# A change to a kernel

A Trainium2 kernel in raw Bass. Each change is traced through the code before it is run; then its result is given, and at the end why.

## The inputs

The reference program's inputs, by name, type and shape:

~~~text
x: float32 [6250, 256]
src: int32 [106250]
dst: int32 [106250]
edge_attr_64: float32 [106250, 64]
L0_gnn_W: float32 [256, 256]
L0_gnn_A: float32 [1, 576]
L1_gnn_W_in: float32 [256, 256]
L1_gnn_b_in: float32 [256]
L1_gnn_W_agg: float32 [3, 256, 256]
L1_gnn_W_self: float32 [3, 256, 256]
L1_gnn_b_hid: float32 [3, 256]
L1_gnn_W_out: float32 [256, 256]
L1_gnn_b_out: float32 [256]
L2_gnn_W_f: float32 [128, 256]
L2_gnn_W_b: float32 [128, 256]
L2_gnn_bias_param: float32 [256]
L3_gnn_W: float32 [256, 256]
~~~

## The kernel

This version passes the check below. Parts that the changes do not touch are left out, as marked.

~~~python
import concourse.bass as bass
from concourse import mybir
from contextlib import ExitStack
FP32 = mybir.dt.float32
I32 = mybir.dt.int32
BF16 = mybir.dt.bfloat16
ALU = mybir.AluOpType
ACT = mybir.ActivationFunctionType
AX = mybir.AxisListType
P = 128
N_NODES = 6250
N_EDGES = 106250
F = 256
E_DIM = 64
NT = -(-N_NODES // P)
NPAD = NT * P
LAST = N_NODES - (NT - 1) * P
J = 8
GE = P * J
NG = -(-N_EDGES // GE)
S = NG * J
EPAD = NG * GE
TAIL = N_EDGES - (NG - 1) * GE
PAD_NODE = NPAD - 1
BIG = 2.0 ** 126
H = F // 2
W0 = F + 4
C_ONE, C_SRC = F, F + 1
EPS = 1e-5
ALPHA = 0.2
def copy(eng, out, in_):
# ... lines 32 to 37 stand in the diff
    def __call__(self, ins):
        self.n += 1
        ins.then_inc(self.sem, 1)
        self.eng.wait_ge(self.sem, self.base + self.n)
class Kernel:
    def __init__(self, nc, ctx, ins, out):
        self.nc, self.ctx, self.ins, self.out = nc, ctx, ins, out
        self.scopes = {}
        sb, dram = self.sb, self.dram
        self.rec_by_dst = dram("rec_by_dst", [EPAD, 2], I32)
        self.rec_by_src = dram("rec_by_src", [EPAD, 2], I32)
        self.key_row = dram("key_row", [EPAD], I32)
        self.tab_z = dram("tab_z", [NPAD, W0], FP32)
        self.tab_h = [dram(f"tab_h{k}", [NPAD, 3 * F], BF16) for k in range(3)]
        self.tab_fb = [dram(f"tab_{k}", [NPAD, 3 * H], BF16) for k in ("f", "b")]
        self.tab_g = dram("tab_g", [NPAD, 3 * F], BF16)
        self.bounds = sb("bounds", [1, 2, 2, NG], I32)
        self.ident = sb("ident", [P, P], FP32)
        self.ones = sb("ones", [P, P], FP32)
        self.before = sb("before", [P, P], FP32)
        self.col = sb("col", [P, P], FP32)
        self.node_id = sb("node_id", [P, NT], FP32)
        self.tile_no = sb("tile_no", [P, NT], FP32)
        self.neg_base = sb("neg_base", [P, NT], FP32)
    def sb(self, name, shape, dt):
        return self.ctx.enter_context(self.nc.sbuf_tensor(name, shape, dt))
    def ps(self, name, shape, dt):
        return self.ctx.enter_context(self.nc.psum_tensor(name, shape, dt))
    def sem(self, scope, name):
        if scope not in self.scopes:
            self.scopes[scope] = handles = []
            scope.callback(self.nc.all_engine_barrier)
            scope.callback(self.nc.clear_and_free_semaphores, handles)
        self.scopes[scope].append(self.nc.alloc_semaphore(name))
        return self.scopes[scope][-1]
    def dram(self, name, shape, dt):
        return self.nc.dram_tensor(name, shape, dt, kind="Internal").ap()
    def constants(self):
        nc = self.nc
        with ExitStack() as c:
# ... lines 78 to 81 left out
            iot = c.enter_context(nc.sbuf_tensor("iot", [P, P], I32))
            iob = c.enter_context(nc.sbuf_tensor("iob", [P, NT], I32))
            ion = c.enter_context(nc.sbuf_tensor("ion", [P, NT], I32))
            block = c.enter_context(nc.Block())
# ... lines 86 to 100 left out
            def _(dve):
                dve.wait_ge(ids_made, 3)
                dve.tensor_copy(self.col[:, :], iot[:, :]).then_inc(cast, 1)
# ... lines 104 to 107 left out
    def edges(self):
        nc = self.nc
        src, dst = self.ins["src"], self.ins["dst"]
# ... lines 111 to 115 left out
        with ExitStack() as c:
            def sb(name, shape, dt):
                return c.enter_context(nc.sbuf_tensor(name, shape, dt))
            def sem(name):
                return self.sem(c, name)
# ... lines 121 to 133 left out
            at = sb("at", [P, 2, J, E_DIM], FP32)
            prod = sb("prod", [P, J, E_DIM], FP32)
            pc = c.enter_context(nc.psum_tensor("pc", [P, 2, 256], FP32))
# ... lines 137 to 139 left out
            attr_free, steps, tile_steps, attr_steps = sem("attr_free"), sem("steps"), sem("tile_steps"), sem("attr_steps")
            block = c.enter_context(nc.Block())
            n_loads = 2 * (3 if rest else 2)
            @block.sync
            def _(sp):
                sp.wait_ge(padded, 1)
                for w, a in enumerate((src, dst)):
# ... lines 147 to 159 left out
                with sp.Fori(0, (NG - 2) // 2) as i:
                    for q in range(2):
                        sp.wait_ge(attr_free, i * 2 + (q + 1))
                        sp.dma_start(at[:, q, :, :].rearrange("p j d -> p (j d)"),
                                     attr_full[bass.ds(i * 2 + q, 1), :, :].rearrange("g p x -> (g p) x")
                                     ).then_inc(attr_in[q], 16)
                sp.wait_ge(attr_free, NG - 1)
                sp.dma_start(at[:, 0, :, :].rearrange("p j d -> p (j d)"), attr_full[NG - 2, :, :]).then_inc(attr_in[0], 16)
                sp.wait_ge(attr_free, NG)
                sp.wait_ge(padded, 2)
                sp.dma_start(at[0:whole, 1, :, :],
                             attr[first:first + whole * J, :].rearrange("(p j) d -> p j d", j=J)).then_inc(attr_in[1], 16)
                if rest:
                    sp.dma_start(at[whole:whole + 1, 1, 0:rest, :],
# ... lines 174 to 177 left out
            def _(dve):
                dve.memset(ids[:, :, NG - 1, :], PAD_NODE).then_inc(padded, 1)
                dve.sem_inc(attr_free, 2)
# ... lines 181 to 183 left out
                step = Chain(dve, steps)
# ... lines 185 to 189 left out
                with dve.Fori(0, NT) as b:
                    dve.tensor_scalar(is_b[:, :], tile_f[:, :], self.tile_no[:, bass.ds(b, 1)], 0.0,
                                      ALU.is_equal, ALU.add, accum_out=counts[:, bass.ds(b, 1)]).then_inc(tile_steps, 1)
# ... lines 193 to 195 left out
                step(dve.tensor_tensor_scan(upto[:, :], ones_s[:, 0:NT], total[:, :], 0.0, ALU.mult, ALU.add))
                step(dve.tensor_tensor(start[:, :], upto[:, :], total[:, :], ALU.subtract))
                step(dve.tensor_tensor(start[:, :], start[:, :], pc[:, 0, 0:NT], ALU.add))
                step(dve.tensor_scalar(start[:, :], start[:, :], 1.0, None, ALU.subtract))
                with dve.Fori(0, NT) as b:
                    tstep = Chain(dve, tile_steps, b * 4 + NT)
                    tile_no = self.tile_no[:, bass.ds(b, 1)]
                    tstep(dve.tensor_scalar(is_b[:, :], tile_f[:, :], tile_no, None, ALU.is_equal))
                    tstep(dve.tensor_tensor_scan(run[:, :], ones_s[:, :], is_b[:, :], start[:, bass.ds(b, 1)],
                                                 ALU.mult, ALU.add))
                    tstep(dve.tensor_tensor(here[:, :], is_b[:, :], run[:, :], ALU.mult))
                    tstep(dve.tensor_tensor(place_f[:, :], place_f[:, :], here[:, :], ALU.add))
                step(dve.tensor_copy(place[:, :], place_f[:, :]))
                dve.wait_ge(consts, 16)
                def logits(g, q, wait, base):
                    dve.wait_ge(attr_in[q], wait)
                    astep = Chain(dve, attr_steps, base)
                    astep(dve.tensor_tensor(prod[:, :, :], at[:, q, :, :],
                                            a_e[:, None, :].to_broadcast([P, J, E_DIM]), ALU.mult))
                    dve.sem_inc(attr_free, 1)
                    astep(dve.tensor_reduce(logit_e[:, bass.ds(g, 1), :].rearrange("p g j -> p (g j)"),
                                            prod[:, :, :], AX.X, ALU.add))
                with dve.Fori(0, (NG - 2) // 2) as i:
# ... lines 219 to 221 left out
                dve.memset(at[:, 1, :, :], 0.0).then_inc(padded, 1)
# ... lines 223 to 228 left out
    def ranges(self, order):
        nc = self.nc
        rec_dram = (self.rec_by_dst, self.rec_by_src)[order]
        with ExitStack() as c:
            def sb(name, shape, dt):
                return c.enter_context(nc.sbuf_tensor(f"{name}{order}", shape, dt))
            def sem(name):
                return self.sem(c, f"{name}{order}")
# ... lines 237 to 241 left out
            pT = c.enter_context(nc.psum_tensor(f"rg_pT{order}", [P, 2, P], FP32))
            pR = c.enter_context(nc.psum_tensor(f"rg_pR{order}", [1, 2, P], FP32))
            got, steps, turned, found = sem("rg_got"), sem("rg_steps"), sem("rg_turned"), sem("rg_found")
            block = c.enter_context(nc.Block())
# ... lines 246 to 250 left out
            def _(dve):
                step = Chain(dve, steps)
                dve.wait_ge(got, 16)
                step(dve.tensor_copy(key[:, :, :], rec[:, :, :, 1 - order]))
                step(dve.tensor_reduce(ext[:, 0, :], key[:, :, :], AX.X, ALU.min))
                step(dve.tensor_reduce(ext[:, 1, :], key[:, :, :], AX.X, ALU.max))
                dve.wait_ge(turned, 1)
                step(dve.tensor_reduce(ext_t[:, 0:1], pT[0:NG, 0, :], AX.X, ALU.min))
                step(dve.tensor_reduce(ext_t[:, 1:2], pT[0:NG, 1, :], AX.X, ALU.max))
                step(dve.tensor_scalar(ext_t[:, 1:2], ext_t[:, 1:2], float(P), None, ALU.add))
                dve.wait_ge(turned, 2)
                step(dve.tensor_copy(ext_i[:, :, :], pR[:, :, 0:NG]))
                shift = P.bit_length() - 1
                dve.tensor_scalar(self.bounds[0:1, order, :, :], ext_i[:, :, :], shift, None,
                                  ALU.logical_shift_right).then_inc(found, 1)
                dve.wait_ge(found, 1)
            @block.tensor
            def _(pe):
                pe.wait_ge(steps, 3)
                nc.tensor.transpose(pT[0:NG, 0, :], ext[:, 0, :], self.ident[:, :])
                nc.tensor.transpose(pT[0:NG, 1, :], ext[:, 1, :], self.ident[:, :]).then_inc(turned, 1)
                pe.wait_ge(steps, 6)
                nc.tensor.transpose(pR[:, 0, 0:NG], ext_t[:, 0:1], self.ident[0:NG, 0:NG])
                nc.tensor.transpose(pR[:, 1, 0:NG], ext_t[:, 1:2], self.ident[0:NG, 0:NG]).then_inc(turned, 1)
    def aggregate(self, name, order, table, width, acc, at, zero, count=None):
        nc = self.nc
        rec_dram = (self.rec_by_dst, self.rec_by_src)[order]
        recs = rec_dram.rearrange("(g p j) c -> g p (j c)", p=P, j=J)
        R, GS = 4, 2
        tw = table.shape[1]
        with ExitStack() as c:
            def sb(nm, shape, dt):
                return c.enter_context(nc.sbuf_tensor(f"{name}_{nm}", shape, dt))
            def sem(nm):
                return self.sem(c, f"{name}_{nm}")
# ... lines 286 to 301 stand in the diff
                with sp.Fori(0, NG // R) as i:
                    for s in range(R):
                        sp.wait_ge(rec_free, i * R + (s + 1))
                        sp.dma_start(rec[:, s, :, :].rearrange("p j c -> p (j c)"),
                                     recs[bass.ds(i * R + s, 1), :, :].rearrange("g p x -> (g p) x")).then_inc(rec_in[s], 16)
            @block.gpsimd
            def _(pool):
                with pool.Fori(0, NG // R) as i:
                    for s in range(R):
                        q = s % GS
                        pool.wait_ge(rec_in[s], i * 16 + 16)
                        pool.wait_ge(rows_free, i * R + (s + 1))
                        pool.sem_inc(pool_turns, 1)
                        for j in range(J):
                            pool.indirect_dma_start(
                                out=rows[:, q, j, :], out_offset=None, in_=table,
                                in_offset=bass.IndirectOffsetOnAxis(ap=rec[:, s, j, order:order + 1], axis=0),
# ... lines 319 to 334 stand in the diff
                        g = i * R + s
                        lo = dve.value_load(self.bounds[0:1, order, 0, bass.ds(g, 1)], min_val=0, max_val=NT - 1)
# ... lines 337 to 362 stand in the diff
                        g = i * R + s
                        lo = pe.value_load(self.bounds[0:1, order, 0, bass.ds(g, 1)], min_val=0, max_val=NT - 1)
                        hi = pe.value_load(self.bounds[0:1, order, 1, bass.ds(g, 1)], min_val=1, max_val=NT)
                        pe.wait_ge(rows_in[q], (i * (R // GS) + (s // GS + 1)) * (16 * J))
# ... lines 367 to 384 stand in the diff
        table, rec_all, place, logit_e = self.tab_z, self.rec, self.place, self.logit_e
        recs = self.rec_by_dst.rearrange("(g p j) c -> g p (j c)", p=P, j=J)
        R, GS = 4, 2
        with ExitStack() as c:
            def sb(nm, shape, dt):
                return c.enter_context(nc.sbuf_tensor(f"at_{nm}", shape, dt))
            def ps(nm, shape):
                return c.enter_context(nc.psum_tensor(f"at_{nm}", shape, FP32))
            def sem(nm):
                return self.sem(c, f"at_{nm}")
            rec = sb("rec", [P, R, J, 2], I32)
            keys = sb("keys", [P, GS, GE], I32)
            rows = sb("rows", [P, GS, J, W0], FP32)
            moved = sb("moved", [P, GS, J, 2], I32)
            target = sb("target", [P, GS, J], I32)
            u = sb("u", [P, J], FP32)
            pen = sb("pen", [P, J, P], FP32)
            enters = sb("enters", [P, J, P], FP32)
            junk = sb("junk", [P, J, P], FP32)
            hot_w = sb("hot_w", [P, J, P], FP32)
            umax = sb("umax", [P, NT], FP32)
            mrun = sb("mrun", [P, NT], FP32)
            tmax = sb("tmax", [P, 1], FP32)
            lin = sb("lin", [P, 1], FP32)
            adm = sb("adm", [P, 2], FP32)
            fell = sb("fell", [P, 1], FP32)
            keep = sb("keep", [P, 1], FP32)
            joined = sb("joined", [P, 1], FP32)
            lg = sb("lg", [P, J], FP32)
            lr = sb("lr", [P, J], FP32)
            w = sb("w", [P, J], FP32)
            krel = sb("krel", [P, J], FP32)
            u_on_nodes = ps("u_on_nodes", [P, J, P])
            looked = ps("looked", [P, J, 64])
            sums = ps("sums", [P, 512])
# ... lines 420 to 423 left out
            rec_free, rows_free, keys_free = sem("rec_free"), sem("rows_free"), sem("keys_free")
            copied, zeroed, steps, u_ready, ub_ready = sem("copied"), sem("zeroed"), sem("steps"), sem("u_ready"), sem("ub_ready")
            pen_ready, enters_ready, adm_ready, looked_up = sem("pen_ready"), sem("enters_ready"), sem("adm_ready"), sem("looked_up")
            fell_ready, keep_ready, arg_ready, w_ready = sem("fell_ready"), sem("keep_ready"), sem("arg_ready"), sem("w_ready")
            hot_ready, sums_ready = sem("hot_ready"), sem("sums_ready")
            pool_turns, pe_turns, act_turns = sem("pool_turns"), sem("pe_turns"), sem("act_turns")
            block = c.enter_context(nc.Block())
            K = 15
            def limits(eng, g):
                return (eng.value_load(self.bounds[0:1, 0, 0, bass.ds(g, 1)], min_val=0, max_val=NT - 1),
                        eng.value_load(self.bounds[0:1, 0, 1, bass.ds(g, 1)], min_val=1, max_val=NT))
            @block.sync
            def _(sp):
                with sp.Fori(0, NG // R) as i:
                    for s in range(R):
                        q = s % GS
                        sp.wait_ge(rec_free, i * R + (s + 1))
                        sp.dma_start(rec[:, s, :, :].rearrange("p j c -> p (j c)"),
                                     recs[bass.ds(i * R + s, 1), :, :].rearrange("g p x -> (g p) x")).then_inc(rec_in[s], 16)
                        sp.wait_ge(keys_free, i * R + (s + 1))
                        sp.dma_start(keys[:, q, :],
                                     self.key_row.rearrange("(g e) -> g e", e=GE)[bass.ds(i * R + s, 1), :]
                                     .to_broadcast([P, GE])).then_inc(keys_in[q], 16)
            @block.gpsimd
            def _(pool):
                def scatter(g, q, reused):
                    if reused is not None:
                        pool.wait_ge(sent[q], reused)
                    pool.tensor_copy(moved[:, q, :, :], rec_all[:, bass.ds(g, 1), :, :].rearrange("p g j c -> p (g j) c")
                                     ).then_inc(copied, 1)
                    pool.tensor_copy(target[:, q, :], place[:, bass.ds(g * J, J)]).then_inc(copied, 1)
                    pool.wait_ge(copied, g * 2 + 2)
                    pool.sem_inc(pool_turns, 1)
                    for j in range(J):
                        pool.indirect_dma_start(
                            out=self.rec_by_src, in_=moved[:, q, j, :], in_offset=None,
                            out_offset=bass.IndirectOffsetOnAxis(ap=target[:, q, j:j + 1], axis=0),
                        ).then_inc(sent[q], 16)
                def gather(g, s, q, rec_at):
                    pool.wait_ge(rec_in[s], rec_at)
                    pool.wait_ge(rows_free, g + 1)
                    pool.sem_inc(pool_turns, 1)
                    for j in range(J):
                        pool.indirect_dma_start(
                            out=rows[:, q, j, :], out_offset=None, in_=table,
                            in_offset=bass.IndirectOffsetOnAxis(ap=rec[:, s, j, 0:1], axis=0),
# ... lines 470 to 473 left out
                with pool.Fori(1, NG // R) as i:
# ... lines 475 to 480 left out
            def _(dve):
                dve.memset(acc[:, :, :], 0.0).then_inc(zeroed, 1)
                dve.memset(umax[:, :], -BIG).then_inc(zeroed, 1)
                dve.memset(mrun[:, :], -BIG).then_inc(zeroed, 1)
                dve.memset(degree[:, :], 0.0).then_inc(zeroed, 1)
                dve.wait_ge(zeroed, 4)
                dve.sem_inc(rec_free, R)
                dve.sem_inc(keys_free, GS)
                npair = dve.alloc_register("at_dve_pairs")
                dve.reg_mov(npair, 0)
                with dve.Fori(0, NG // R) as i:
                    for s in range(R):
# ... lines 493 to 496 left out
                        dve.tensor_tensor(u[:, :], rows[:, q, :, C_SRC],
                                          logit_e[:, bass.ds(g, 1), :].rearrange("p g j -> p (g j)"), ALU.add).then_inc(u_ready, 1)
# ... lines 499 to 502 left out
                        with dve.Fori(lo, hi) as b:
                            n = dve.snap(npair)
                            step = Chain(dve, steps, n * K)
                            at_b = bass.ds(b, 1)
# ... lines 507 to 509 left out
                            step(dve.tensor_tensor(junk[:, :, :], u_on_nodes[:, :, :], pen[:, :, :], ALU.add))
# ... lines 511 to 513 left out
                            step(dve.tensor_tensor(lin[:, :], umax[:, at_b], a_dst[:, at_b], ALU.add))
# ... lines 515 to 517 left out
                            step(dve.tensor_scalar(krel[:, :], rec[:, s, :, 1], self.neg_base[:, at_b], None, ALU.add))
                            dve.wait_ge(looked_up, n + 1)
                            step(dve.tensor_tensor(lg[:, :], u[:, :], looked[:, :, 0], ALU.add))
# ... lines 521 to 524 left out
                            for j in range(J):
                                last = dve.tensor_scalar(hot_w[:, j, :], self.col[:, :], krel[:, j:j + 1], w[:, j:j + 1],
                                                         ALU.is_equal, ALU.mult)
                            last.then_inc(hot_ready, 1)
                            dve.wait_ge(enters_ready, n + 1)
                            step(dve.tensor_tensor(degree[:, at_b], degree[:, at_b], joined[:, :], ALU.add))
                            dve.wait_ge(keep_ready, n + 1)
                            dve.wait_ge(sums_ready, n + 1)
                            cell = acc[:, at_b, :].rearrange("p a w -> p (a w)")
                            step(dve.scalar_tensor_tensor(cell, cell, keep[:, :], sums[:, 0:F + 1], ALU.mult, ALU.add))
                            assert step.n == K
                            dve.reg_add(npair, npair, 1)
                        dve.sem_inc(rec_free, 1)
                        dve.sem_inc(keys_free, 1)
            @block.scalar
            def _(act):
                npair = act.alloc_register("at_act_pairs")
                act.reg_mov(npair, 0)
                with act.Fori(0, NG) as g:
                    lo, hi = limits(act, g)
                    with act.Fori(lo, hi) as b:
                        n = act.snap(npair)
# ... lines 547 to 549 left out
                        act.wait_ge(steps, n * K + 7)
                        act.activation(keep[:, :], fell[:, :], ACT.Exp).then_inc(keep_ready, 1)
                        act.wait_ge(steps, n * K + 13)
                        act.activation(w[:, :], lr[:, :], ACT.Exp).then_inc(w_ready, 1)
                        act.reg_add(npair, npair, 1)
            @block.tensor
            def _(pe):
                pe.sem_inc(rows_free, GS)
                npair = pe.alloc_register("at_pe_pairs")
                pe.reg_mov(npair, 0)
                with pe.Fori(0, NG // R) as i:
                    for s in range(R):
# ... lines 562 to 566 left out
                        for j in range(J):
                            last = nc.tensor.matmul(u_on_nodes[:, j, :], u[:, j:j + 1].to_broadcast([P, P]),
                                                    self.ident[:, :], start=True, stop=True)
                        last.then_inc(ub_ready, 1)
                        with pe.Fori(lo, hi) as b:
                            n = pe.snap(npair)
                            pe.wait_ge(enters_ready, n + 1)
                            pe.wait_ge(steps, n * K + 6)
                            for j in range(J):
                                last = nc.tensor.matmul(looked[:, j, 0:2], enters[:, j, :], adm[:, :], start=True, stop=True)
                            last.then_inc(looked_up, 1)
                            pe.wait_ge(hot_ready, n + 1)
                            for j in range(J):
                                last = nc.tensor.matmul(sums[:, 0:F + 1], hot_w[:, j, :], rows[:, q, j, 0:F + 1],
                                                        start=(j == 0), stop=(j == J - 1))
                            last.then_inc(sums_ready, 1)
                            pe.reg_add(npair, npair, 1)
                        pe.wait_ge(sums_ready, pe.snap(npair))
                        pe.sem_inc(rows_free, 1)
    def product(self, name, terms, vectors, finish, finish_steps, prepare=None, prepare_steps=0, bufs=(), stores=()):
        nc = self.nc
        nk = len(terms)
        with ExitStack() as c:
            def sb(nm, shape, dt):
                return c.enter_context(nc.sbuf_tensor(f"{name}_{nm}", shape, dt))
            def sem(nm):
                return self.sem(c, f"{name}_{nm}")
            xin = sb("xin", [P, 2, nk, F], FP32)
            xT = sb("xT", [P, 2, 2 * nk, P], FP32)
            weights, vecs, loads = [], [], []
            for k, (_, w) in enumerate(terms):
                if w.shape[0] == F:
                    weights.append(sb(f"w{k}", [P, 2, F], FP32))
                    loads.append((weights[k][:, :, :], w.rearrange("(c k) n -> k c n", k=P)))
                else:
                    weights.append(w)
            for k, v in enumerate(vectors):
                vecs.append(sb(f"v{k}", [P, v.shape[0]], FP32))
                loads.append((vecs[k][:, :], row_on_all(v)))
            buf = {nm: sb(nm, [P, 2] + shape, dt) for nm, shape, dt in bufs}
            pT = c.enter_context(nc.psum_tensor(f"{name}_pT", [P, 2, 4, P], FP32))
            pY = c.enter_context(nc.psum_tensor(f"{name}_pY", [P, 2, 512], FP32))
            loaded, prepared, fetched, turned, xT_ready = sem("loaded"), sem("prepared"), sem("fetched"), sem("turned"), sem("xT_ready")
            y_ready, finished, psteps, fsteps = sem("y_ready"), sem("finished"), sem("psteps"), sem("fsteps")
            stored = [sem(f"stored{s}") for s in range(2)]
            block = c.enter_context(nc.Block())
# ... lines 613 to 623 stand in the diff
                    sp.dma_start(dst, src).then_inc(loaded, 16)
                def body(t, s, used):
                    sp.wait_ge(finished, t + 1)
                    for rows, part in stores:
                        sp.dma_start(rows.rearrange("(b p) f -> b p f", p=P)[bass.ds(t, 1), :, :]
                                     .rearrange("b p f -> (b p) f"), part(buf, s)).then_inc(stored[s], 16)
                if stores:
                    over_tiles(sp, body)
                    for s in range(2):
                        sp.wait_ge(stored[s], 16 * len(stores) * ((NT + 1 - s) // 2))
            @block.vector
            def _(dve):
                def prep(t):
                    step = Chain(dve, psteps, t * prepare_steps)
                    prepare(dve, step, t)
# ... lines 639 to 646 stand in the diff
                    step = Chain(dve, fsteps, t * finish_steps)
                    finish(dve, step, t, pY[:, s, 0:F], {nm: b[:, s] for nm, b in buf.items()}, vecs)
                    assert step.n == finish_steps
                    dve.sem_inc(finished, 1)
# ... lines 651 to 656 stand in the diff
                def fetch(t, s):
                    if prepare:
                        act.wait_ge(prepared, t + 1)
# ... lines 660 to 670 stand in the diff
                def turn(t, s):
                    pe.wait_ge(fetched, (t + 1) * nk)
                    for k in range(nk):
                        for h in range(2):
                            last = nc.tensor.transpose(pT[:, s, 2 * k + h, :], xin[:, s, k, h * P:(h + 1) * P],
# ... lines 676 to 682 stand in the diff
                        pe.wait_ge(finished, t - 1)
                    for k in range(nk):
                        for h in range(2):
                            last = nc.tensor.matmul(pY[:, s, 0:F], xT[:, s, 2 * k + h, :], weights[k][:, h, :],
                                                    start=(k == 0 and h == 0), stop=(k == nk - 1 and h == 1))
                    last.then_inc(y_ready, 1)
                if loads:
                    pe.wait_ge(loaded, 16 * len(loads))
                turn(0, 0)
                over_tiles(pe, body)
    def statistics(self, name, combine, steps_of_tile, setup=None, setup_steps=0, vectors=()):
        nc = self.nc
        with ExitStack() as c:
            def sem(nm):
                return self.sem(c, f"{name}_{nm}")
            vecs = [c.enter_context(nc.sbuf_tensor(f"{name}_v{k}", [P, v.shape[0]], FP32)) for k, v in enumerate(vectors)]
            ssteps, tsteps, loaded = sem("ssteps"), sem("tsteps"), sem("loaded")
            block = c.enter_context(nc.Block())
            @block.sync
            def _(sp):
                for dst, v in zip(vecs, vectors):
                    sp.dma_start(dst[:, :], row_on_all(v)).then_inc(loaded, 16)
            @block.vector
            def _(dve):
                if vectors:
                    dve.wait_ge(loaded, 16 * len(vectors))
                step = Chain(dve, ssteps)
                if setup:
                    setup(dve, step)
                with dve.Fori(0, NT) as t:
                    step = Chain(dve, tsteps, t * (steps_of_tile + 4))
# ... lines 714 to 717 left out
    def moments(self, dve, step, t):
        step(copy(dve, self.xt[:, :], tile(self.x, t)))
        step(dve.bn_stats(self.bn[:, 0:6], self.xt[:, :]))
        dve.sem_inc(self.dve_turns, 1)
        step(dve.bn_aggr(self.bn[:, 6:8], self.bn[:, 0:6]))
        step(copy(dve, tile(self.moment, t), self.bn[:, 6:8]))
    def inverse_deviation(self, name):
        nc = self.nc
        with ExitStack() as c:
            added, rooted, inverted = (self.sem(c, f"{name}_{nm}") for nm in ("added", "rooted", "inverted"))
            block = c.enter_context(nc.Block())
            var = self.moment[:, :, 1]
            @block.vector
            def _(dve):
                dve.tensor_scalar(var, var, EPS, None, ALU.add).then_inc(added, 1)
# ... lines 733 to 736 left out
            def _(act):
                act.wait_ge(added, 1)
                act.activation(var, var, ACT.Sqrt).then_inc(rooted, 1)
    def normalize(self, dve, step, t):
        x = tile(self.x, t)
        step(dve.tensor_scalar(x, x, self.moment[:, bass.ds(t, 1), 0], self.moment[:, bass.ds(t, 1), 1],
                               ALU.subtract, ALU.mult))
    def split(self, dve, step, parts, v, width):
        r = self.rest[:, 0:width]
# ... lines 746 to 749 left out
    def load_nodes(self):
        nc = self.nc
        x, w_z, w_f, w_b = (self.ins[n] for n in ("x", "L0_gnn_W", "L2_gnn_W_f", "L2_gnn_W_b"))
        with ExitStack() as c:
            wr = c.enter_context(nc.sbuf_tensor("ln_w", [P, 4, F], FP32))
            pw = c.enter_context(nc.psum_tensor("ln_pw", [P, 4, 2, P], FP32))
            cleared, nodes_in, w_in, turned, kept = (self.sem(c, f"ln_{n}")
                                                     for n in ("cleared", "nodes_in", "w_in", "turned", "kept"))
            block = c.enter_context(nc.Block())
# ... lines 759 to 768 left out
            def _(dve):
                dve.memset(self.x[:, NT - 1, :], 0.0).then_inc(cleared, 1)
                dve.wait_ge(turned, 1)
                for m in range(4):
                    dst = (self.w_z, self.w_fb)[m // 2]
                    dve.tensor_copy(dst[:, :, (m % 2) * P:(m % 2 + 1) * P], pw[:, m, :, :]).then_inc(kept, 1)
                dve.wait_ge(kept, 4)
            @block.tensor
            def _(pe):
                pe.wait_ge(w_in, 48)
                for m in range(4):
                    for h in range(2):
                        last = nc.tensor.transpose(pw[:, m, h, :], wr[:, m, h * P:(h + 1) * P], self.ident[:, :])
                last.then_inc(turned, 1)
    def degree_factors(self):
        nc = self.nc
        with ExitStack() as c:
            steps, rooted = (self.sem(c, f"df_{n}") for n in ("steps", "rooted"))
            safe = c.enter_context(nc.sbuf_tensor("df_safe", [P, NT], FP32))
            some = c.enter_context(nc.sbuf_tensor("df_some", [P, NT], FP32))
            block = c.enter_context(nc.Block())
            @block.vector
            def _(dve):
                step = Chain(dve, steps)
                step(dve.tensor_scalar(self.r_in[:, :], self.deg_src[:, :], 1.0, None, ALU.add))
                step(dve.tensor_scalar(self.r_out[:, :], self.deg_dst[:, :], 1.0, None, ALU.add))
# ... lines 795 to 804 left out
            def _(act):
                act.wait_ge(steps, 4)
                for a in (self.r_in, self.r_out, safe):
                    act.activation(a[:, :], a[:, :], ACT.Sqrt).then_inc(rooted, 1)
    def finish_nodes(self):
        nc = self.nc
        CH = 7
        with ExitStack() as c:
            steps, stored = (self.sem(c, f"fn_{n}") for n in ("steps", "stored"))
            block = c.enter_context(nc.Block())
            @block.vector
            def _(dve):
                with dve.Fori(0, NT) as t:
                    step = Chain(dve, steps, t)
                    self.normalize(dve, step, t)
            @block.sync
            def _(sp):
                for b in range(0, NT - CH, CH):
                    sp.wait_ge(steps, b + CH)
# ... lines 824 to 826 left out
                sp.wait_ge(steps, NT)
# ... lines 828 to 831 left out
def tile(a, t):
    return a[:, bass.ds(t, 1), :].rearrange("p b f -> p (b f)")
def build(nc, ins, out):
    with ExitStack() as ctx:
        k = Kernel(nc, ctx, ins, out)
        sb = k.sb
        k.x = sb("x", [P, NT, F], FP32)
        k.acc = acc = sb("acc", [P, NT, F + 1], FP32)
        k.moment = sb("moment", [P, NT, 2], FP32)
        k.bn = sb("bn", [P, 8], FP32)
        k.dve_turns = ctx.enter_context(nc.semaphore("dve_turns"))
# ... lines 843 to 855 left out
        with ExitStack() as c:
            def scoped(name, shape, dt):
                return c.enter_context(nc.sbuf_tensor(name, shape, dt))
# ... lines 859 to 864 left out
            def finish_z(dve, step, t, y, buf, vec):
# ... lines 866 to 869 left out
                step(dve.tensor_reduce(buf["row"][:, C_SRC:C_SRC + 1], k.tmp[:, :], AX.X, ALU.add))
                step(dve.tensor_tensor(k.tmp[:, :], z, vec[1][:, :], ALU.mult))
                step(dve.tensor_reduce(a_dst[:, bass.ds(t, 1)], k.tmp[:, :], AX.X, ALU.add))
            k.product("z", [(k.x, k.w_z)], [ins["L0_gnn_A"][0, 0:F], ins["L0_gnn_A"][0, F:2 * F]], finish_z, 6,
                      bufs=[("row", [W0], FP32)], stores=[(k.tab_z, lambda b, s: b["row"][:, s, :])])
            k.attention(acc, a_dst, k.deg_dst)
        k.ranges(1)
        def softmax_setup(dve, step):
            step(dve.tensor_scalar(acc[:, :, F], acc[:, :, F], 2.0 ** -100, None, ALU.max))
            step(dve.reciprocal(acc[:, :, F], acc[:, :, F]))
        def add_attention(dve, step, t, vec):
            x = tile(k.x, t)
            step(dve.scalar_tensor_tensor(x, tile(acc, t)[:, 0:F], acc[:, bass.ds(t, 1), F], x, ALU.mult, ALU.add))
        k.statistics("s0", add_attention, 1, softmax_setup)
        with ExitStack() as c:
            h = c.enter_context(nc.sbuf_tensor("h", [P, NT, F], FP32))
            parts = [("parts", [3, F], BF16)]
            def three(buf, width=F):
# ... lines 888 to 890 left out
            def finish_in(dve, step, t, y, buf, vec):
                step(dve.tensor_tensor(tile(h, t), y, vec[0][:, :], ALU.add))
                k.split(dve, step, three(buf["parts"]), tile(h, t), F)
            k.product("in", [(k.x, ins["L1_gnn_W_in"])], [ins["L1_gnn_b_in"]], finish_in, 5,
                      prepare=k.normalize, prepare_steps=1, bufs=parts, stores=[(k.tab_h[0], row_of)])
            def mean(dve, step, t):
                a = tile(acc, t)[:, 0:F]
                step(dve.tensor_scalar(a, a, k.mean_src[:, bass.ds(t, 1)], None, ALU.mult))
            def finish_layer(dve, step, t, y, buf, vec):
                step(dve.tensor_tensor(k.tmp[:, :], y, vec[0][:, :], ALU.add))
                step(dve.tensor_scalar(tile(h, t), k.tmp[:, :], 0.0, None, ALU.max))
                k.split(dve, step, three(buf["parts"]), tile(h, t), F)
            for layer in range(3):
                k.aggregate(f"h{layer}", 1, k.tab_h[layer], F, acc, 0, True, count=k.deg_src if layer == 0 else None)
                if layer == 0:
                    k.degree_factors()
                k.product(f"l{layer}", [(acc, ins["L1_gnn_W_agg"][layer]), (h, ins["L1_gnn_W_self"][layer])],
                          [ins["L1_gnn_b_hid"][layer]], finish_layer, 6, prepare=mean, prepare_steps=1,
                          bufs=parts if layer < 2 else [("parts", [3, F], BF16)],
                          stores=[(k.tab_h[layer + 1], row_of)] if layer < 2 else [])
            def finish_out(dve, step, t, y, buf, vec):
                x = tile(k.x, t)
                step(dve.tensor_tensor(k.tmp[:, :], y, vec[0][:, :], ALU.add))
                step(dve.tensor_tensor(x, x, k.tmp[:, :], ALU.add))
# ... lines 915 to 917 left out
        def finish_fb(dve, step, t, y, buf, vec):
            for w, r in enumerate((k.r_out, k.r_in)):
                a = tile(acc, t)[:, w * H:(w + 1) * H]
                step(dve.tensor_scalar(a, y[:, w * H:(w + 1) * H], r[:, bass.ds(t, 1)], None, ALU.mult))
                k.split(dve, step, [buf[f"parts{w}"][:, p, :] for p in range(3)], a, H)
        k.product("fb", [(k.x, k.w_fb)], [], finish_fb, 10, prepare=k.normalize, prepare_steps=1,
# ... lines 924 to 926 left out
        k.aggregate("f", 1, k.tab_fb[0], H, acc, 0, False)
        k.aggregate("b", 0, k.tab_fb[1], H, acc, H, False)
        def add_fb(dve, step, t, vec):
            x = tile(k.x, t)
            for w, r in enumerate((k.r_in, k.r_out)):
                cols = slice(w * H, (w + 1) * H)
                step(dve.scalar_tensor_tensor(k.tmp[:, cols], tile(acc, t)[:, cols], r[:, bass.ds(t, 1)], vec[0][:, cols],
                                              ALU.mult, ALU.add))
            step(dve.tensor_tensor(x, x, k.tmp[:, :], ALU.add))
        k.statistics("s2", add_fb, 3, vectors=[ins["L2_gnn_bias_param"]])
        def finish_g(dve, step, t, y, buf, vec):
            step(dve.tensor_scalar(k.tmp[:, :], y, k.r_dst[:, bass.ds(t, 1)], None, ALU.mult))
            k.split(dve, step, [buf["parts"][:, p, :] for p in range(3)], k.tmp[:, :], F)
        k.product("g", [(k.x, ins["L3_gnn_W"])], [], finish_g, 5, prepare=k.normalize, prepare_steps=1,
                  bufs=[("parts", [3, F], BF16)],
                  stores=[(k.tab_g, lambda b, s: b["parts"][:, s, :, :].rearrange("p c f -> p (c f)"))])
        k.aggregate("gg", 0, k.tab_g, F, acc, 0, True)
        def add_g(dve, step, t, vec):
            x = tile(k.x, t)
            step(dve.scalar_tensor_tensor(x, tile(acc, t)[:, 0:F], k.r_dst[:, bass.ds(t, 1)], x, ALU.mult, ALU.add))
        k.statistics("s3", add_g, 1)
        k.finish_nodes()
_INS = ['x', 'src', 'dst', 'edge_attr_64', 'L0_gnn_W', 'L0_gnn_A', 'L1_gnn_W_in', 'L1_gnn_b_in', 'L1_gnn_W_agg',
# ... lines 950 to 966 left out
~~~

## The check

Each version is built for the chip and then run in the instruction-level simulator with its race detector on. The run must end, and the outputs must be finite and agree with the reference within bounds. A version can fail by a data race, a semaphore race, a deadlock, NaN or inf, wrong values, a read of memory that it has not written, or a refusal by the build. The simulator fills memory that was never written with NaN and refuses most reads of bytes that still belong to an earlier tile.

## Change 1, to the kernel above

~~~diff
--- before.py
+++ after.py
@@ -32,6 +32,8 @@
     return eng.tensor_scalar(out, in_, 1.0, None, ALU.mult)
 def row_on_all(row):
     return row.rearrange("(a n) -> a n", a=1).to_broadcast([P, row.shape[0]])
+def is_int(t, least):
+    return isinstance(t, int) and t >= least
 class Chain:
     def __init__(self, eng, sem, base=0):
         self.eng, self.sem, self.base, self.n = eng, sem, base, 0
@@ -286,16 +288,16 @@
             rec = sb("rec", [P, R, J, 2], I32)
             rows = sb("rows", [P, GS, J, tw], BF16)
             krel = sb("krel", [P, J], FP32)
-            hot = sb("hot", [P, J, P], BF16)
+            hot = sb("hot", [P, 2 * J, P], BF16)
             one = sb("one", [P, 1], BF16)
-            sums = c.enter_context(nc.psum_tensor(f"{name}_sums", [P, 512], FP32))
-            members = c.enter_context(nc.psum_tensor(f"{name}_members", [P, 512], FP32))
+            sums = c.enter_context(nc.psum_tensor(f"{name}_sums", [P, 2 * 512], FP32))
+            members = c.enter_context(nc.psum_tensor(f"{name}_members", [P, 2 * 512], FP32))
             rec_in = [sem(f"rec_in{s}") for s in range(R)]
             rows_in = [sem(f"rows_in{s}") for s in range(GS)]
             rows_free = sem("rows_free")
             rec_free = sem("rec_free")
             pool_turns, pe_turns = sem("pool_turns"), sem("pe_turns")
-            hot_ready, sums_ready, steps, zeroed = sem("hot_ready"), sem("sums_ready"), sem("steps"), sem("zeroed")
+            hot_ready, sums_ready, steps, zeroed, added = sem("hot_ready"), sem("sums_ready"), sem("steps"), sem("zeroed"), sem("added")
             block = c.enter_context(nc.Block())
             @block.sync
             def _(sp):
@@ -319,16 +321,30 @@
                             ).then_inc(rows_in[q], 16)
             @block.vector
             def _(dve):
-                K = 3 if count is not None else 2
                 dve.memset(one[:, :], 1.0).then_inc(zeroed, 1)
+                dve.memset(sums[:, 512:1024], 0.0).then_inc(zeroed, 1)
+                dve.memset(members[:, 512:1024], 0.0).then_inc(zeroed, 1)
                 if zero:
                     dve.memset(acc[:, :, at:at + width], 0.0).then_inc(zeroed, 1)
                 if count is not None:
                     dve.memset(count[:, :], 0.0).then_inc(zeroed, 1)
-                dve.wait_ge(zeroed, 1 + (1 if zero else 0) + (1 if count is not None else 0))
+                dve.wait_ge(zeroed, 3 + (1 if zero else 0) + (1 if count is not None else 0))
                 dve.sem_inc(rec_free, R)
+                dve.sem_inc(added, 1)
                 npair = dve.alloc_register(f"{name}_dve_pairs")
+                slot = dve.alloc_register(f"{name}_dve_slot")
+                last_b = dve.alloc_register(f"{name}_dve_tile")
                 dve.reg_mov(npair, 0)
+                dve.reg_mov(slot, 0)
+                dve.reg_mov(last_b, 0)
+                def add_last(n, sl, b):
+                    cell = acc[:, bass.ds(b, 1), at:at + width].rearrange("p a w -> p (a w)")
+                    dve.wait_ge(added, n + 1)
+                    if count is not None:
+                        many = count[:, bass.ds(b, 1)]
+                        dve.tensor_tensor(many, many, members[:, bass.ds((1 - sl) * 512, 1)], ALU.add).then_inc(steps, 1)
+                    dve.tensor_tensor(cell, cell, sums[:, bass.ds((1 - sl) * 512, width)], ALU.add).then_inc(added, 1)
+                K = 2 if count is not None else 1
                 with dve.Fori(0, NG // R) as i:
                     for s in range(R):
                         dve.wait_ge(rec_in[s], i * 16 + 16)
@@ -337,26 +353,39 @@
                         hi = dve.value_load(self.bounds[0:1, order, 1, bass.ds(g, 1)], min_val=1, max_val=NT)
                         with dve.Fori(lo, hi) as b:
                             n = dve.snap(npair)
+                            sl = dve.snap(slot, min_val=0, max_val=1)
+                            b_last = dve.snap(last_b, min_val=0, max_val=NT - 1)
                             dve.tensor_scalar(krel[:, :], rec[:, s, :, 1 - order], self.neg_base[:, bass.ds(b, 1)],
                                               None, ALU.add).then_inc(steps, 1)
                             dve.wait_ge(steps, n * K + 1)
-                            dve.tensor_tensor(hot[:, :, :], self.col[:, None, :].to_broadcast([P, J, P]),
+                            dve.tensor_tensor(hot[:, bass.ds(sl * J, J), :], self.col[:, None, :].to_broadcast([P, J, P]),
                                               krel[:, :, None].to_broadcast([P, J, P]), ALU.is_equal).then_inc(hot_ready, 1)
                             dve.wait_ge(sums_ready, n + 1)
-                            dst = acc[:, bass.ds(b, 1), at:at + width].rearrange("p a w -> p (a w)")
-                            dve.tensor_tensor(dst, dst, sums[:, 0:width], ALU.add).then_inc(steps, 1)
-                            if count is not None:
-                                cell = count[:, bass.ds(b, 1)]
-                                dve.tensor_tensor(cell, cell, members[:, 0:1], ALU.add).then_inc(steps, 1)
-                            dve.wait_ge(steps, n * K + K)
+                            add_last(n, sl, b_last)
+                            dve.reg_mov(last_b, b)
                             dve.reg_add(npair, npair, 1)
+                            dve.reg_sub(slot, 1, slot)
                         dve.sem_inc(rec_free, 1)
+                n = dve.snap(npair)
+                sl = dve.snap(slot, min_val=0, max_val=1)
+                b_last = dve.snap(last_b, min_val=0, max_val=NT - 1)
+                dve.wait_ge(sums_ready, n + 1)
+                if count is not None:
+                    dve.sem_inc(steps, 1)
+                add_last(n, sl, b_last)
+                dve.wait_ge(added, n + 2)
+                if count is not None:
+                    dve.wait_ge(steps, n * K + 2)
+                dve.sem_inc(rec_free, 1)
             @block.tensor
             def _(pe):
-                pe.wait_ge(zeroed, 1)
+                pe.wait_ge(zeroed, 3)
                 pe.sem_inc(rows_free, GS)
+                pe.sem_inc(sums_ready, 1)
                 npair = pe.alloc_register(f"{name}_pe_pairs")
+                slot = pe.alloc_register(f"{name}_pe_slot")
                 pe.reg_mov(npair, 0)
+                pe.reg_mov(slot, 0)
                 with pe.Fori(0, NG // R) as i:
                     for s in range(R):
                         q = s % GS
@@ -367,18 +396,22 @@
                         pe.sem_inc(pe_turns, 1)
                         with pe.Fori(lo, hi) as b:
                             n = pe.snap(npair)
+                            sl = pe.snap(slot, min_val=0, max_val=1)
+                            pe.wait_ge(added, n + 1)
                             pe.wait_ge(hot_ready, n + 1)
+                            out = sums[:, bass.ds(sl * 512, width)]
                             for j in range(J):
+                                hot_j = hot[:, bass.ds(sl * J + j, 1), :].rearrange("p a n -> p (a n)")
                                 for part in range(3):
-                                    last = nc.tensor.matmul(sums[:, 0:width], hot[:, j, :],
-                                                            rows[:, q, j, part * width:(part + 1) * width],
+                                    last = nc.tensor.matmul(out, hot_j, rows[:, q, j, part * width:(part + 1) * width],
                                                             start=(j == 0 and part == 0), stop=(j == J - 1 and part == 2))
                                 if count is not None:
-                                    last = nc.tensor.matmul(members[:, 0:1], hot[:, j, :], one[:, :],
+                                    last = nc.tensor.matmul(members[:, bass.ds(sl * 512, 1)], hot_j, one[:, :],
                                                             start=(j == 0), stop=(j == J - 1))
                             last.then_inc(sums_ready, 1)
                             pe.reg_add(npair, npair, 1)
-                        pe.wait_ge(sums_ready, pe.snap(npair))
+                            pe.reg_sub(slot, 1, slot)
+                        pe.wait_ge(sums_ready, pe.snap(npair) + 1)
                         pe.sem_inc(rows_free, 1)
     def attention(self, acc, a_dst, degree):
         nc = self.nc
@@ -613,11 +646,11 @@
             def over_tiles(eng, body):
                 body(0, 0, None)
                 body(1, 1, None)
-                with eng.Fori(1, NT // 2) as i:
+                with eng.Fori(1, NT // 2 - 1) as i:
                     for s in range(2):
                         body(i * 2 + s, s, i)
-                for t in range(NT // 2 * 2, NT):
-                    body(t, t % 2, NT // 2)
+                for t in range((NT // 2 - 1) * 2, NT):
+                    body(t, t % 2, t // 2)
             @block.sync
             def _(sp):
                 for dst, src in loads:
@@ -639,8 +672,8 @@
                     assert step.n == prepare_steps
                     dve.sem_inc(prepared, 1)
                 def body(t, s, used):
-                    if prepare and not (isinstance(t, int) and t == NT - 1):
-                        prep(t + 1)
+                    if prepare and not is_int(t, NT - 2):
+                        prep(t + 2)
                     dve.wait_ge(y_ready, t + 1)
                     if stores and used is not None:
                         dve.wait_ge(stored[s], used * (16 * len(stores)))
@@ -651,6 +684,7 @@
                 dve.wait_ge(loaded, 16 * len(loads))
                 if prepare:
                     prep(0)
+                    prep(1)
                 over_tiles(dve, body)
             @block.scalar
             def _(act):
@@ -660,11 +694,12 @@
                     for k, (a, _) in enumerate(terms):
                         act.activation(xin[:, s, k, :], tile(a, t)[:, 0:F], ACT.Copy).then_inc(fetched, 1)
                 fetch(0, 0)
+                fetch(1, 1)
                 def body(t, s, used):
-                    if not (isinstance(t, int) and t == NT - 1):
-                        fetch(t + 1, 1 - s)
                     act.wait_ge(turned, t + 1)
                     act.activation(xT[:, s, :, :], pT[:, s, 0:2 * nk, :], ACT.Copy).then_inc(xT_ready, 1)
+                    if not is_int(t, NT - 2):
+                        fetch(t + 2, s)
                 over_tiles(act, body)
             @block.tensor
             def _(pe):
@@ -676,7 +711,7 @@
                                                        self.ident[:, :])
                     last.then_inc(turned, 1)
                 def body(t, s, used):
-                    if not (isinstance(t, int) and t == NT - 1):
+                    if not is_int(t, NT - 1):
                         turn(t + 1, 1 - s)
                     pe.wait_ge(xT_ready, t + 1)
                     if used is not None:
~~~

### Trace

**Step 1. The diff in order.**
- `is_int` is a new helper at module level.
- `hot` grows to `[P, 2 * J, P]` BF16. `sums` and `members` grow to 1024 FP32, two banks each. A semaphore `added` is new.
- DVE prologue: two memsets of the second banks, `zeroed` now counts to 3 plus options, `added` gets 1, registers `slot` and `last_b` appear, and `add_last` adds the other slot's result. K drops by one.
- DVE loop: `hot` is written at slot `sl`, then the previous pair is added. An epilogue adds the last pair and increments `rec_free` once more.
- PE: waits `zeroed` 3, increments `sums_ready` by 1, waits `added`, and writes slot `sl`. The per-group wait becomes `snap(npair) + 1`.
- `over_tiles`: the loop ends one trip earlier and the static tail is longer.
- `product`: `prep` and `fetch` run two tiles ahead. `turn` is only rewritten through the helper.

**Step 2. Do PSUM slots and `hot` slots hold up?**
DVE at pair n waits `sums_ready` n+1, which is the initial 1 plus matmuls 0..n-1, then reads slot 1-sl. PE at pair n waits `added` n+1.
- n=0: `added` is 1 from `sem_inc`. PE writes slot 0. DVE adds slot 1, which `dve.memset(sums[:, 512:1024], 0.0)` filled, to tile 0. That adds zero.
- n=1: PE needs `added` 2, so DVE's read of slot 1 has finished.
- Middle n: the slot PE writes was read by the add of trip n-1, which raised `added` to n+1.

`members` is read by an instruction that increments `steps`, not `added`. The wait `steps >= n * K + 1` before `hot` includes it, and PE waits `hot_ready`, so that read is ordered too. The two engines use different banks. `hot` slot sl at n was read by matmuls n-2; DVE waited `sums_ready >= n` in trip n-1. Closed.

**Step 3. Do the counts meet at the end?**
After N pairs, `added` is 1 + N. The final add makes N+2, as waited. With `count`, `steps` is 2N plus `sem_inc` 1 plus the last `many`, giving 2N+2, as waited. The final `many` may touch the same tile as the preceding one. Its wait on `added >= N + 1` is for an add issued after that one, and the Trainium skill's PSUM page calls the VectorE queue strict FIFO. Without `count`, K=1 and only `krel` increments `steps`. Closed.

**Step 4. May `krel` be overwritten early?**
`krel` of trip n is written after `hot` of trip n-1 read it, with no semaphore on that read in between. It is a write after a read on one engine. The Trainium skill's VectorE page says the next op does not start until the pipe is empty, and warns only of read after write. Little risk remains.

**Step 5. `zeroed` and `sums_ready` with new sources.**
PE waits `zeroed` 3. The first three increments are `one`, `sums`, `members`, in order on DVE. `sums_ready` starts with a PE `sem_inc` that precedes every matmul. Neither wait can be met by an unintended increment.

**Step 6. `rec` slots: who frees them now?**
`rec` has R=4 slots. SP waits `rec_free >= i * R + (s + 1)`, so the load of group G needs G+1. DVE starts it with `dve.sem_inc(rec_free, R)`, unchanged, and increments after each group. So load 4, into slot 0, needs 5: DVE's release after group 0.

There are two readers of `rec[:, 0]`: DVE's `krel`, and Pool's eight gathers with `ap=rec[:, s, j, order:order + 1]`. Before the change, each trip waited `sums_ready >= n + 1` meaning the matmul of this same pair, which waited `rows_in`, which the gathers increment. The release therefore followed the gathers. Is that still so?

Now the count includes an initial 1, so the same line waits only for pair n-1. Run group 0:
- DVE waits `rec_in[0] >= 16`, writes `krel` and `hot`.
- n=0: `sums_ready >= 1` is met by `pe.sem_inc(sums_ready, 1)`; `added >= 1` by DVE itself.
- It adds the zero slot, and if the group covers one tile, leaves the loop and does `dve.sem_inc(rec_free, 1)`, making 5.
- SP, after loads 0 to 3, passes 5 and writes `rec[:, 0]` with group 4.
- Pool waits `rec_in[0]` 16 and `rows_free` 1, then issues gathers that read `rec[:, 0]`.

No wait on DVE's or SP's path includes any gather, `rows_in` or matmul of group 0.

**Step 7. Do single-tile groups occur?**
106250 edges over 6250 nodes are 17 per node on average, about 2176 per full tile, while a group holds 1024 records. The 104 groups meet only 48 boundaries between 49 tiles, so many groups must lie within one tile. Group 0 is normally one, with 1024 records against some 2176 in tile 0. With more tiles in a group, the last trip would wait for an earlier matmul of the same group, which covers the gathers; that does not help here.

**Step 8. Does another semaphore close it in later groups?**
For a single-pair group g, the add waits the matmul of the pair before, in group g-1. That proves gather g-1, not gather g. The release for g then lets SP write slot g mod 4 with group g+4. `rows_free` holds Pool back, not SP, and makes the gather later rather than earlier. The trailing `dve.sem_inc(rec_free, 1)` comes after all work and supplies no order; SP's largest wait, 104, does not need it. The initial R thus allows a release one pair too early. The DMA write and the gathers' reads of `rec` are unordered.

**Step 9. `product`, briefly.**
NT=49. The loop now covers t=2..45, then 46, 47, 48 with `used` 23, 23, 24. Slot 0 before tile 46 had tiles 0..44, 23 stores; before 48, 24; slot 1 before 47 had 23. These match. `prep(t + 2)` stops at 48, from t=46. `fetch(t + 2, s)` comes after `turned >= t + 1`, so `xin[s]` has been read. For `xT[s]`, `turn(t)` was issued on PE after the matmuls of t-2, and the skill's TensorE page says matmuls complete in program order. Closed.

**Step 10. New operands.**
Moving slot offsets reach at most 512 + 256 columns in `sums` and 15 in `hot`, within bounds. `reg_sub(slot, 1, slot)` has an immediate first; the Trainium skill does not say whether that is legal.

**Step 11. Weighing.**
The double-buffered banks and the product pipeline hold. The fault is the early `rec_free`: from the first `aggregate`, SP may rewrite a `rec` slot while Pool's gathers of that group still read it. The missing order exists on every schedule, and a race detector should report it before any wrong row shows in the output. A semaphore report on `rec_in` is the lesser alternative. The forecast is a data race.

Verdict before the run: it fails with a data race (chance of passing: 10 in 100).

### Result

The version failed with a data race.

~~~text
RaceCondition: Single-core race (core 0)
WRITE(h0_rec) without proper synchronization with prior op READ(h0_rec) that updates h0_rows_in0 to 16, but this WRITE only waited on h0_rows_in0 >= 0 since its last clear or decrement (6774 increments before that are not counted). The current op is SDMA packets on HWDGE queue of SP (qSPDynamicHW) engines 0,1,2,3,4,5,6,7,8,9,10,11,12,13,14,15 (#435 on engine 0).
Prior Instruction I-3117 :  PL DMACopy out=[dt.bfloat16@h0_rows_set:[[12288, 128], [1, 768]]] in=[dt.bfloat16@tab_h0_set:[[768, 6272], [1, 768]], dt.int32@h0_rec_set+1:[[64, 128], [1, 1]], R[Pool_last_index_3115]] queue=qPoolDynamic mode=Copy oob_is_err=True cce_op=AluOpType.bypass single_packet=False ant_dge_precooked=False  update:S[h0_rows_in0]+=16
Current Instruction I-3070 :  SP DMACopy out=[dt.int32@h0_rec_set:[[64, 128], [1, 16]], R64[SP_bcreg0_lo:SP_bcreg0_hi]] in=[dt.int32@rec_by_src_set:R[SP_tmp_3068][[16, 128], [1, 16]], R64[SP_bcreg0_lo:SP_bcreg0_hi]] queue=qSPDynamicHW mode=Copy oob_is_err=True cce_op=AluOpType.bypass single_packet=False ant_dge_precooked=True  update:S[h0_rec_in0]+=16
~~~

## Trying a fix

Step 6 found this: I-3117 is a Pool gather reading h0_rec, its first 16 on h0_rows_in0; I-3070 is SP's reload, ordered after h0_rows_in0 >= 0 only. The repair must put the group's gathers before rec_free, at DVE's release, which also orders krel.

~~~diff
--- before.py
+++ after.py
@@ -366,4 +366,5 @@
                             dve.reg_add(npair, npair, 1)
                             dve.reg_sub(slot, 1, slot)
+                        dve.wait_ge(rows_in[s % GS], (i * (R // GS) + (s // GS + 1)) * (16 * J))
                         dve.sem_inc(rec_free, 1)
                 n = dve.snap(npair)
~~~

The wait uses the count that PE uses, so all eight gathers of the group end before SP is released. Gathers two groups later increment the same semaphore only after PE counted this group's full increments. No cycle arises: PE needs only hot_ready and added from trips DVE has already issued. Left risks are the unwaited reuse of krel and the final count add, both in order on DVE, and faults the early stop hid. A pass is likely. Chance of passing: 84 in 100.

The patched version failed with a data race.

~~~text
RaceCondition: Single-core race (core 0)
WRITE(h0_krel) without proper synchronization with prior op READ(h0_krel) which is DVE instruction #5092, but this WRITE is only synchronized with DVE instructions through #5091.
Prior Instruction I-3304 : DVE TensorTensor out=[dt.bfloat16@h0_hot_set:R[DVE_tmp_3311][[2048, 128], [1, 1024]]] in=[dt.float32@col_set:[[128, 128], [0, 8], [1, 128]], dt.float32@h0_krel_set:[[8, 128], [1, 8], [0, 128]]] op=AluOpType.is_equal  update:S[h0_hot_ready]++1
[cut]
~~~

### A second try, on top of the first

The rec report is gone; the krel race that Step 4 set aside now shows, so that patch closed its fault only. The message names READ(h0_krel) by DVE #5092, the is_equal I-3304 updating h0_hot_ready; the WRITE is ordered through #5091 only. The rest is cut. In code, the wait on steps covers krel's write, issued just before hot. The next trip rewrites krel. Formerly sums_ready >= n + 1 meant this pair's matmul, which waited on hot_ready n + 1, and K covered the add. With pe.sem_inc(sums_ready, 1) it reaches pair n-1 only, and added >= n + 1 ends before hot. A repair must put hot's completion before the next krel write. A hot_ready wait after add_last does so without waiting for this pair's matmuls. The accumulators already wait on added or steps.

~~~diff
--- before.py
+++ after.py
@@ -363,4 +363,5 @@
                             dve.wait_ge(sums_ready, n + 1)
                             add_last(n, sl, b_last)
+                            dve.wait_ge(hot_ready, n + 1)
                             dve.reg_mov(last_b, b)
                             dve.reg_add(npair, npair, 1)
~~~

After pair n, hot_ready holds n + 1 once that pair's is_equal completes, so every later krel write, in the same or the next group, follows the read. Only DVE raises hot_ready and it waits on its own issued instruction, so no deadlock or uncounted increment arises. The final count add is ordered by added N + 1, whose increment comes after the previous count add. The main remaining risk is a fault in product or the epilogue that was never reached. Chance of passing: 85 in 100.

The patched version passed the check.

The run confirms the two waits together; the krel wait alone was never run, and the patched version was not run on a chip. The patch cures both faults and keeps the double buffers. The `rows_in` wait holds DVE at the end of each group until its gathers land, which gives up some lookahead into the next group. The first try called the reuse of `krel` "in order on DVE"; the check did not accept that order.

## Why change 1 failed

A slot that an engine and another queue's gathers both read may be released to a DMA only when the last of these reads is known to have finished; the first message states this by what the write had waited on. In the passing kernel the wait for the matmul of the same pair protected `rec`, since PE had waited on `rows_in` before it.

The same wait protected `krel`. The rule of the second fault is that the check orders a write after an earlier read on DVE only through a completion that was waited on or an explicit drain; issue order on DVE is not counted. The prefilled `sums_ready` took this wait away from both at once. For `krel` the change also dropped `dve.wait_ge(steps, n * K + K)` at the end of the trip, which had waited for an add issued after the `hot` instruction.

For `rec`, results on a chip could be wrong: the DMA page says nothing orders DMAs across the engines short of a completion semaphore, so a gather could take group 4's indices.

The trace in hindsight. Step 6 decided the first fault, by asking which wait now proves that the gathers have finished.

Step 8 misplaces the cause: "The initial R thus allows a release one pair too early". R = 4 is unchanged from the passing kernel; the one-pair slip comes from `pe.sem_inc(sums_ready, 1)`, as Step 6 had it.

Step 4 found the missing semaphore but dismissed it with "Little risk remains". The second run reports exactly that reuse. The same VectorE page adds that a next op that is not held starts earlier, so its sentence on the empty pipe did not close `krel`.

Step 10's doubt about `reg_sub(slot, 1, slot)` is settled: the patched version was built and passed with that line.

To carry over. When a semaphore gets an initial increment so that a consumer can run one pair behind, check everything that the old wait ordered: a release of a slot that a DMA gather also reads needs a wait that still follows the last reader, and the next write of a scratch tile on the same engine needs such a wait or an explicit drain.
